# A change to a kernel

A Trainium2 kernel in raw Bass for eight cores. Each change is traced through the code before it is run; then its result is given, and at the end why.

## The inputs

From the reference program:

~~~python
kernel_name = 'mk_recurrent_d1_jaxref_1024_c9a68d'
def setup_inputs(seed: int = 0):
    np.random.seed(seed)
    _w = jnp.asarray
    def _L0_attn_setup():
        import jax, jax.numpy as jnp
        import numpy as np
        B, L, E, H, G, W, D = (2, 4096, 1024, 16, 2, 256, 64)
        def _rope(q, k, sin, cos):
            qe, qo = (q[..., ::2], q[..., 1::2])
            ke, ko = (k[..., ::2], k[..., 1::2])
            q_rot = jnp.concatenate([qe * cos - qo * sin, qe * sin + qo * cos], axis=-1)
            k_rot = jnp.concatenate([ke * cos - ko * sin, ke * sin + ko * cos], axis=-1)
            return (q_rot, k_rot)
        key = jax.random.key(seed)
        ks = jax.random.split(key, 8)
        kv_dim = E // (H // G)
        s = 0.02
        return {'x': jax.random.normal(ks[0], (B, L, E), jnp.float32), 'Wq1': jax.random.normal(ks[1], (E, E), jnp.float32) * s, 'Wq2': jax.random.normal(ks[2], (E, E), jnp.float32) * s, 'Wk1': jax.random.normal(ks[3], (E, kv_dim), jnp.float32) * s, 'Wk2': jax.random.normal(ks[4], (E, kv_dim), jnp.float32) * s, 'Wv': jax.random.normal(ks[5], (E, kv_dim), jnp.float32) * s, 'Wout': jax.random.normal(ks[6], (E, E), jnp.float32) * s, 'bout': jnp.zeros((E,), jnp.float32), 'lq1': jnp.full((D,), 0.1, jnp.float32), 'lk1': jnp.full((D,), 0.1, jnp.float32), 'lq2': jnp.full((D,), -0.1, jnp.float32), 'lk2': jnp.full((D,), -0.1, jnp.float32)}
    _L0_attn_in = _L0_attn_setup()
    def _L0_ffn_setup():
        import jax, jax.numpy as jnp
        import numpy as np
        DIM = 1024
        HIDDEN = 3072
        SCALE = 1.0 / 127.0
        def _dequant(w_int, dtype):
            return w_int.astype(dtype) * jnp.asarray(SCALE, dtype)
        key = jax.random.key(seed)
        k_x, k_g, k_u, k_d = jax.random.split(key, 4)
        x = jax.random.normal(k_x, (4, 2048, DIM), dtype=jnp.float32)
        w_gate = jax.random.randint(k_g, (HIDDEN, DIM), -127, 128, dtype=jnp.int32)
        w_up = jax.random.randint(k_u, (HIDDEN, DIM), -127, 128, dtype=jnp.int32)
        w_down = jax.random.randint(k_d, (DIM, HIDDEN), -127, 128, dtype=jnp.int32)
        return {'x': x, 'w_gate': w_gate, 'w_up': w_up, 'w_down': w_down}
    _L0_ffn_in = _L0_ffn_setup()
    _d = {
        "L0_attn_x": _L0_attn_in["x"],
        "L0_attn_Wq1": _L0_attn_in["Wq1"],
        "L0_attn_Wq2": _L0_attn_in["Wq2"],
        "L0_attn_Wk1": _L0_attn_in["Wk1"],
        "L0_attn_Wk2": _L0_attn_in["Wk2"],
        "L0_attn_Wv": _L0_attn_in["Wv"],
        "L0_attn_Wout": _L0_attn_in["Wout"],
        "L0_attn_bout": _L0_attn_in["bout"],
        "L0_attn_lq1": _L0_attn_in["lq1"],
        "L0_attn_lk1": _L0_attn_in["lk1"],
        "L0_attn_lq2": _L0_attn_in["lq2"],
        "L0_attn_lk2": _L0_attn_in["lk2"],
        "L0_ffn_w_gate": _L0_ffn_in["w_gate"],
        "L0_ffn_w_up": _L0_ffn_in["w_up"],
        "L0_ffn_w_down": _L0_ffn_in["w_down"],
    }
    _x0 = _d["L0_attn_x"]
    _d["L0_attn_x"] = jax.random.normal(jax.random.fold_in(jax.random.key(seed), 1), (2, 16384, 1024), dtype=_x0.dtype)
    del _x0
    return _d
~~~

## The kernel

This version passes the check below. Parts that the changes do not touch are left out, as marked.

~~~python
import numpy as np
from contextlib import ExitStack
import concourse.bass as bass
import concourse.mybir as mybir
from concourse.bass_utils import run_bass_kernel_spmd
F32 = mybir.dt.float32
BF16 = mybir.dt.bfloat16
I32 = mybir.dt.int32
AF = mybir.ActivationFunctionType
ALU = mybir.AluOpType
AX = mybir.AxisListType
B, L, E, H, G, W, D = 2, 16384, 1024, 16, 2, 256, 64
HID = 3072
# ... lines 14 to 16 left out
AW = 2176
ACH = AW // 128
HT = 512
NH = QPC // HT
NGRP = NH // 2
EPS = 1e-5
INV127 = 1.0 / 127.0
C_GATE = 0.5 * INV127
C_DOWN = 0.25 * INV127 ** 3
# ... lines 26 to 43 stand in the diff
NST = SPG * NGRP
NU = 256
NJ = 8 * NH
NEND = NST + 3
NA = 3
NG = 6
NX = 4
UNITS = []
for _s in range(NST):
    _u = sum(map(len, UNITS))
    UNITS.append(list(range(_u, min(_u + (2 if NM <= _s < SPG else 1), NU))))
assert sum(map(len, UNITS)) == NU
STEP_OF = {u: s for s, us in enumerate(UNITS) for u in us}
def _core_tables(qq):
    inv = np.exp(np.arange(0, D, 2, dtype=np.float64) * (-np.log(10000.0) / D))
    pos = (2048 * qq + np.arange(AW, dtype=np.float64))[None, :]
# ... lines 60 to 68 left out
    return (i // NM) * SPG + i % NM
def d_step(dd):
    return (dd // ND) * SPG + NM + dd % ND
def recip_step(v):
    return STEP_OF[2 * v + 1] + 1
def combine_step(u):
    r = recip_step(u // 2)
# ... lines 76 to 88 stand in the diff
    OUT_STEP.append(max(d_step(_j), value_step(8 * (_j // 8) + 7) + 1, OUT_STEP[-1] + 1 if _j else 0))
OUT_AT = {s: j for j, s in enumerate(OUT_STEP)}
assert len(VALUE_AT) == NU // 4 and max(OUT_STEP) < NST
LN_AT = {SPG * g + 45 + 2 * c: 8 * g + c for g in range(NGRP - 1) for c in range(8)}
SHARED = []
for _s in range(NEND):
    SHARED += [("op", OUT_AT[_s])] if _s in OUT_AT else []
    SHARED += [("av", VALUE_AT[_s])] if _s in VALUE_AT else []
TURN = {use: n for n, use in enumerate(SHARED)}
Q_AT = {STEP_OF[16 * (b - 2) + 8] + 2: b for b in range(2, ACH)}
def build_nc():
    nc = bass.Bass("TRN2", target_bir_lowering=False)
    ap = lambda name, shape, dt, kind: nc.dram_tensor(name, shape, dt, kind=kind).ap()
    x_attn = ap("x_attn", [AW, E], F32, "ExternalInput")
    x_ffn = ap("x_ffn", [QPC, E], F32, "ExternalInput")
    x_res = ap("x_res", [NJ * 128, HT], F32, "ExternalInput")
    wk_f = ap("wk_f", [128, 2048], F32, "ExternalInput")
    wv_f = ap("wv_f", [128, 1024], F32, "ExternalInput")
    wq_f = ap("wq_f", [NPS * 128, 2048], F32, "ExternalInput")
# ... lines 108 to 111 left out
    wd_i = ap("wd_i", [8 * 128, HID], I32, "ExternalInput")
    tcos = ap("tcos", [128, AW], F32, "ExternalInput")
    tsin = ap("tsin", [128, AW], F32, "ExternalInput")
# ... lines 115 to 117 left out
    scr_wd = ap("scr_wd", [8 * 128, HID], BF16, "Internal")
    scr_q = ap("scr_q", [ACH, 2, 128, 1024], BF16, "Internal")
    with ExitStack() as ctx:
        sb = lambda n, s, d: ctx.enter_context(nc.sbuf_tensor(n, s, d))
        mksem = lambda n: ctx.enter_context(nc.semaphore(n))
# ... lines 123 to 125 left out
        bcol = sb("bcol", [128, 8], F32)
        lamt = sb("lamt", [128, 8], F32)
        lamc = sb("lamc", [128, 8], F32)
        k_sb = [sb(f"k_sb{i}", [128, AW], BF16) for i in range(2)]
        v_tm = sb("v_tm", [128, ACH, 128], BF16)
        xn_fm = sb("xn_fm", [128, 8, 2 * HT], BF16)
        wgut = [sb(f"wgut{i}", [128, 16, 128], BF16) for i in range(NWB)]
        q_sb = [sb(f"q_sb{i}", [128, 2, 2, 4, 128], BF16) for i in range(2)]
        s_const = mksem("s_const")
        s_iden = mksem("s_iden")
# ... lines 136 to 147 stand in the diff
                    e.dma_start(out=q_sb[b % 2][r0:r0 + 32].rearrange("p i b s t -> p i (b s t)"),
                                in_=scr_q[b, half].rearrange("(i h r) x -> h r i x", i=2, h=2)[hh]
                                ).then_inc(s_qb[b % 2], 16)
        s_lv = mksem("s_lv")
        s_lm = mksem("s_lm")
        s_lr = mksem("s_lr")
        s_lb = mksem("s_lb")
        s_le = mksem("s_le")
        s_lc = mksem("s_lc")
        s_bo = mksem("s_bo")
        s_xa = [mksem(f"s_xa{i}") for i in range(4)]
        s_tab = [mksem(f"s_tab{i}") for i in range(NTB)]
        s_wk = mksem("s_wk")
        s_wks = mksem("s_wks")
        s_wq = [mksem(f"s_wq{i}") for i in range(NPS)]
# ... lines 163 to 170 left out
        s_axv = mksem("s_axv")
        s_pj = mksem("s_pj")
        s_r1 = mksem("s_r1")
        s_r2 = mksem("s_r2")
        s_q1 = mksem("s_q1")
        s_q2 = mksem("s_q2")
        s_pv = mksem("s_pv")
        s_vv = mksem("s_vv")
        with ExitStack() as c1:
# ... lines 180 to 185 stand in the diff
            wk_sb = sb1("wk_sb", [128, 8, 256], BF16)
            wv_sb = sb1("wv_sb", [128, 8, 128], BF16)
            wq_sb = sb1("wq_sb", [128, NPS, 8, 256], BF16)
            cos_sb = [sb1(f"cos_sb{i}", [128, TB[i][1]], F32) for i in range(NTB)]
# ... lines 190 to 196 stand in the diff
            ve = sb1("ve", [128, NCK], F32)
            rstd = sb1("rstd", [128, NCK], F32)
            abias = sb1("abias", [128, NCK], F32)
            lv_sb = sb1("lv_sb", [1, 256], F32)
            dots = sb1("dots", [1, 130], F32)
            bo_sb = sb1("bo_sb", [128, 8], F32)
            ps_e = [ps1(f"ps_e{i}", [128, 512], F32) for i in range(2)]
            ps_o = [ps1(f"ps_o{i}", [128, 512], F32) for i in range(2)]
            ps_x = [ps1(f"ps_x{i}", [128, 8, 128], BF16) for i in range(2)]
            ps_v = ps1("ps_v", [128, 512], F32)
            ps_lam = ps1("ps_lam", [128, 2], F32)
            def chunk_src(i):
                c = ORDER[i]
                if c < ACH:
                    return x_attn[c * 128:(c + 1) * 128, :]
                return x_ffn[(c - ACH) * 128:(c - ACH + 1) * 128, :]
# ... lines 213 to 225 stand in the diff
                    def rsqrt(i):
                        e.wait_ge(s_amv, i + 1)
                        e.tensor_tensor(ve[:, i:i + 1], mvb[:, i, 1:2], epsb[:], ALU.add).then_inc(s_ave, 1)
                        e.wait_ge(s_ave, i + 1)
# ... lines 230 to 267 stand in the diff
                        e.tensor_tensor(d2, cut(rt[2]), cut(rt[3]), ALU.add).then_inc(s_q2, 1)
                @blk.sync
                def _(e):
                    def load_x(i):
                        if i >= 4:
                            e.wait_ge(s_axe, i - 3)
                        e.dma_start(out=xa_f32[i % 4][:], in_=chunk_src(i)).then_inc(s_xa[i % 4], 16)
                    def load_tab(tb):
# ... lines 276 to 292 stand in the diff
                                r0 = g * 64 + half * 32
                                e.dma_start(out=k_sb[br][r0:r0 + 32, t0:t1],
# ... lines 295 to 320 stand in the diff
                        e.wait_ge(s_axe, i + 1)
                        if i >= 2:
                            e.wait_ge(s_axv, i - 1)
                        for k in range(8):
                            ins = e.transpose(ps_x[i % 2][:, k, :], xa_tm[i % 2][:, k * 128:(k + 1) * 128],
# ... lines 326 to 336 stand in the diff
                        for half, ps in ((0, ps_e), (1, ps_o)):
# ... lines 338 to 371 stand in the diff
                @blk.vector
                def _(e):
                    def stats(i):
                        buf = xa_f32[i % 4]
                        e.wait_ge(s_xa[i % 4], 16 * (i // 4 + 1))
                        e.bn_stats(bnb[:, i % 2, 0:6], buf[:, 0:512])
                        e.bn_stats(bnb[:, i % 2, 6:12], buf[:, 512:1024]).then_inc(s_ast, 1)
                        e.wait_ge(s_ast, i + 1)
                        e.bn_aggr(mvb[:, i, :], bnb[:, i % 2, :]).then_inc(s_amv, 1)
                    def shift(i):
# ... lines 382 to 390 stand in the diff
                        if pp >= 1:
                            e.wait_ge(s_q1, pp)
                        cs, sn = cos_sb[tb][:], sin_sb[tb][:]
                        pe, po = ps_e[pp % 2][:, 0:tn], ps_o[pp % 2][:, 0:tn]
                        e.tensor_tensor(rt[0][:, 0:tn], pe, cs, ALU.mult)
                        e.tensor_tensor(rt[1][:, 0:tn], po, sn, ALU.mult).then_inc(s_r1, 1)
                        if pp >= 1:
                            e.wait_ge(s_q2, pp)
                        e.tensor_tensor(rt[2][:, 0:tn], pe, sn, ALU.mult)
                        e.tensor_tensor(rt[3][:, 0:tn], po, cs, ALU.mult).then_inc(s_r2, 1)
# ... lines 401 to 405 left out
                    def evict_x(i):
                        e.wait_ge(s_axt, i + 1)
                        e.tensor_copy(chunk_dst(i), ps_x[i % 2][:]).then_inc(s_axv, 1)
                    for i in range(4):
                        stats(i)
                        if i >= 1:
                            shift(i - 1)
                        if i >= 2:
                            evict_x(i - 2)
                    shift(3)
                    evict_x(2)
# ... lines 417 to 432 stand in the diff
                                            ALU.mult).then_inc(s_lm, 1)
# ... lines 434 to 440 stand in the diff
                            e.wait_ge(s_lc, 1)
                            e.tensor_scalar(lamt[:, 5:6], lamt[:, 4:5], 0.8, None, ALU.add).then_inc(s_lc, 1)
                            e.wait_ge(s_lc, 2)
                            e.tensor_scalar(lamt[:, 6:7], lamt[:, 5:6], 0.1, 0.9,
                                            ALU.max, ALU.min).then_inc(s_lc, 1)
                            e.wait_ge(s_lc, 3)
                            for i in range(4):
                                ins = e.tensor_scalar(lamc[:, 2 * i + 1:2 * i + 2], lamt[:, 6:7], -1.0, None,
                                                      ALU.mult)
                                if i == 3:
                                    ins.then_inc(s_lamc, 1)
                @blk.scalar
                def _(e):
                    def normalise(i):
                        e.wait_ge(s_xa[i % 4], 16 * (i // 4 + 1))
                        e.wait_ge(s_abi, i + 1)
                        if i >= 2:
                            e.wait_ge(s_axt, i - 1)
                        e.activation(xa_tm[i % 2][:], xa_f32[i % 4][:], AF.Identity,
                                     bias=abias[:, i:i + 1], scale=rstd[:, i:i + 1]).then_inc(s_axe, 1)
                    def evict_x(i):
                        e.wait_ge(s_axt, i + 1)
                        e.activation(chunk_dst(i), ps_x[i % 2][:], AF.Identity,
# ... lines 464 to 488 stand in the diff
        s_wo = mksem("s_wo")
        s_x = mksem("s_x")
        s_xw = [mksem(f"s_xw{i}") for i in range(NX)]
        s_out = [mksem(f"s_out{i}") for i in range(NX)]
        s_st = mksem("s_st")
        s_mv = mksem("s_mv")
# ... lines 495 to 517 left out
        with ExitStack() as c2:
# ... lines 519 to 551 left out
            with nc.Block("main") as blk:
                @blk.gpsimd
                def _(e):
# ... lines 555 to 559 left out
                    def rsqrt(c):
                        e.wait_ge(s_mv, c + 1)
                        e.tensor_tensor(ve2[:], mvb2[:, 1:2], epsb[:], ALU.add).then_inc(s_ve, 1)
                        e.wait_ge(s_ve, c + 1)
                        if c >= 1:
                            e.wait_ge(s_xe, c)
                        e.tensor_tensor(rstd2[:], ve2[:], mhalf[:], ALU.pow).then_inc(s_rd, 1)
                    def signs(v):
# ... lines 568 to 570 left out
                        e.tensor_tensor(rl[:, v % 4, :], rz[:, v % 4, :], lamc[:], ALU.mult).then_inc(s_rl, 1)
                    def scale(u):
# ... lines 573 to 575 left out
                        e.tensor_tensor(p4, p4, rl[:, (u // 2) % 4, i:i + 4].unsqueeze(2).to_broadcast([128, 4, 256]),
                                        ALU.mult).then_inc(s_sc, 1)
                    def add_x(j):
                        e.wait_ge(s_pr, j + 1)
                        e.wait_ge(s_xw[j % NX], 16 * (j // NX + 1))
                        e.tensor_tensor(xw[j % NX][:], xw[j % NX][:], g_sb[j % NG][:], ALU.add).then_inc(s_os, 1)
                    for s in range(NEND):
# ... lines 583 to 591 stand in the diff
                                        in_=wout[128 * k:128 * k + 256, :].rearrange("(k p) n -> p k n", p=128)
                                        ).then_inc(s_wo, 16)
                        for v in RECIP_AT.get(s, []):
                            signs(v)
                            scale(2 * v)
                            scale(2 * v + 1)
                        if s - 1 in LN_AT:
                            rsqrt(LN_AT[s - 1])
# ... lines 600 to 602 left out
                def _(e):
# ... lines 604 to 614 left out
                    def load_down(dd):
                        ct = dd % 8
                        if dd < 8:
                            e.wait_ge(s_pd[ct], 16)
                        if dd >= NWD:
                            e.wait_ge(s_ga, d_step(dd - NWD) + 1)
                        e.dma_start(out=wd_sb[dd % NWD][:].rearrange("p k n -> p (k n)"),
                                    in_=scr_wd[ct * 128:(ct + 1) * 128, :]).then_inc(s_wd[dd % NWD], 16)
# ... lines 623 to 626 left out
                    def transpose_d(u):
                        qd, c = divmod(u, 4)
# ... lines 629 to 633 left out
                    def transpose_x(c):
# ... lines 635 to 637 left out
                        e.dma_start_transpose(out=xn_fm[:, :, (c % 8) * 128:(c % 8 + 1) * 128],
                                              in_=xn_tm[:]).then_inc(s_xv, 16)
                    def store(j):
                        e.wait_ge(s_os, j + 1)
                        e.dma_start(out=out[j * 128:(j + 1) * 128, :], in_=xw[j % NX][:]).then_inc(s_out[j % NX], 16)
                    for s in range(NEND):
                        if s < NM and s % 2 == 0:
                            store_tile(s // 2)
# ... lines 646 to 654 stand in the diff
                            load_down((s - 24) // 6)
                        if NM < s <= NST and not is_m(s - 1) and d_index(s - 1) + NWD < ND * NGRP:
                            load_down(d_index(s - 1) + NWD)
                        if s in Q_AT:
                            b = Q_AT[s]
                            e.wait_ge(s_s, 16 * (b - 2) + 8)
# ... lines 661 to 666 left out
                        for u in COMBINE_AT.get(s - 1, []):
# ... lines 668 to 677 left out
                def _(e):
                    def scores(u):
                        t, c = divmod(u, 8)
                        n, qt = divmod(t, 2)
                        b = n + qt
                        if u == 0 or u == 16 * 15:
                            e.wait_ge(s_kc[u // 240], 16 * 8)
# ... lines 685 to 688 left out
                        for p in range(2):
                            for h in range(2):
                                po = 64 * h
                                ins = e.matmul(ps_s[(2 * u + h) % 3][:, p, :],
# ... lines 693 to 695 left out
                                if p == 1 and h == 1:
                                    ins.then_inc(s_s, 1)
                    def bank_free(use):
# ... lines 699 to 701 left out
                        grp, r = divmod(w, 2 * NM + ND)
                        if r >= 2 * NM:
                            e.wait_ge(s_u, d_step(grp * ND + r - 2 * NM) + 1)
                        elif r % 2 == 0:
# ... lines 706 to 708 left out
                    def gate(i):
                        w, hf = divmod(i, 2)
# ... lines 711 to 715 left out
                        elif hf == 0:
                            e.wait_ge(s_w[w % NWB], 16 * ((w - 24) // NWB + 1))
                        bank_free(gate_use(i))
                        for k in range(8):
                            ins = e.matmul(ps_f[gate_use(i) % 3][:], wgut[w % NWB][:, k, :], half_of(xn_fm[:, k, :], hf),
                                           start=(k == 0), stop=(k == 7))
                            if k == 7:
                                ins.then_inc(s_ga, 1)
                    def up(i):
                        w, hf = divmod(i, 2)
                        bank_free(gate_use(i) + 1)
                        for k in range(8):
                            ins = e.matmul(ps_f[(gate_use(i) + 1) % 3][:], wgut[w % NWB][:, 8 + k, :],
                                           half_of(xn_fm[:, k, :], hf), start=(k == 0), stop=(k == 7))
                            if k == 7:
                                ins.then_inc(s_up, 1)
                    def down(dd, part):
                        grp, r = divmod(dd, ND)
                        hf = r // 8
                        if part == 0:
# ... lines 736 to 739 left out
                        elif r == 0:
                            e.wait_ge(s_h, NM * grp + 45)
                        for k in range(12 * part, 12 * part + 12):
# ... lines 743 to 746 left out
                            ins = e.matmul(ps_f[down_use(dd) % 3][:], wd_sb[dd % NWD][:, k, :],
                                           half_of(h_sb[:, k, :], hf), start=(k == 0), stop=(k == 23))
                            if k == 23:
                                ins.then_inc(s_ga, 1)
# ... lines 751 to 755 left out
                    def values(qd):
                        shared_free(("av", qd))
                        ps = ps_m[TURN["av", qd] % 2]
                        n = qd // 4
                        for c in range(4):
                            e.wait_ge(s_dt[c], 16 * (qd + 1))
                        for kb in range(2):
                            for g in range(2):
                                ins = e.matmul(ps[64 * g:64 * g + 64, :].rearrange("p (c t) -> p c t", t=128),
                                               v_tm[:, n + kb, 64 * g:64 * g + 64],
                                               dT_sb[qd % 2][:, :, 2 * g + kb, :],
                                               start=(kb == 0), stop=(kb == 1))
                                if kb == 1 and g == 1:
                                    ins.then_inc(s_av, 1)
                    def project_out(j):
                        hh, ct = divmod(j, 8)
# ... lines 772 to 775 left out
                        for k in range(8):
                            ins = e.matmul(ps_m[TURN["op", j] % 2][:], wout_sb[:, k, ct * 128:(ct + 1) * 128],
                                           a_sb[hh % NA][:, k, :], start=(k == 0), stop=(k == 7))
                            if k == 7:
                                ins.then_inc(s_ow, 1)
                    for s in range(NST):
# ... lines 782 to 796 left out
                        if s in VALUE_AT:
                            values(VALUE_AT[s])
                @blk.vector
                def _(e):
# ... lines 801 to 816 left out
                    def gate_out(j):
                        e.wait_ge(s_ow, j + 1)
                        e.wait_ge(s_u, d_step(j) + 1)
                        if j == 0:
                            e.wait_ge(s_bc, 1)
                        g = g_sb[j % NG][:]
                        e.scalar_tensor_tensor(g, ps_m[TURN["op", j] % 2][:], bcol[:, j % 8:j % 8 + 1], g,
                                               ALU.add, ALU.mult).then_inc(s_pr, 1)
                    def gate_in(s):
                        e.wait_ge(s_th, s + 1)
                        if is_m(s):
# ... lines 828 to 830 left out
                            e.scalar_tensor_tensor(u_sb[i % 2][:], tnh[s % 2][:], 1.0, ps_f[gate_use(i) % 3][:],
                                                   ALU.add, ALU.mult).then_inc(s_u, 1)
                        else:
# ... lines 834 to 836 left out
                            e.scalar_tensor_tensor(g_sb[dd % NG][:], tnh[s % 2][:], 1.0,
                                                   ps_f[down_use(dd) % 3][:], ALU.add, ALU.mult).then_inc(s_u, 1)
                    def hidden(i):
                        e.wait_ge(s_up, i + 1)
                        e.wait_ge(s_u, m_step(i) + 1)
                        e.tensor_tensor(half_of(h_sb[:, i % NM // 2, :], i % 2), ps_f[(gate_use(i) + 1) % 3][:],
                                        u_sb[i % 2][:], ALU.mult).then_inc(s_h, 1)
                    for s in range(NEND):
# ... lines 845 to 849 left out
                        if s - 2 in LN_AT:
                            c = LN_AT[s - 2]
                            e.wait_ge(s_rd, c + 1)
                            e.scalar_tensor_tensor(abias2[:], mvb2[:, 0:1], -1.0, rstd2[:],
                                                   ALU.mult, ALU.mult).then_inc(s_bi, 1)
# ... lines 855 to 858 left out
                        for v in RECIP_AT.get(s, []):
                            recips(v)
                        for u in COMBINE_AT.get(s, []):
# ... lines 862 to 872 left out
                def _(e):
                    def exps(u, h):
# ... lines 875 to 877 left out
                        for p in range(2):
                            i = 2 * h + p
                            zi = 4 * (u % 2) + i
                            ins = e.activation(p_sb[u % 4][:, h, p, :], ps_s[(2 * u + h) % 3][:, p, :], AF.Exp,
                                               bias=negm[:, u % 4, i:i + 1], scale=1.0,
                                               accum_out=zs[:, (u // 2) % 4, zi:zi + 1])
                            if p == 1:
                                ins.then_inc(s_p, 1)
                    def evict_a(qd):
                        t, ch = divmod(qd, 2)
                        hh, tt = divmod(t, 4)
# ... lines 889 to 891 left out
                        e.activation(a_sb[hh % NA][:, 4 * ch:4 * ch + 4, tt * 128:(tt + 1) * 128],
                                     ps_m[TURN["av", qd] % 2][:].rearrange("p (c t) -> p c t", t=128),
                                     AF.Identity, bias=zbias[:], scale=C_DOWN).then_inc(s_ae, 1)
                    def normalise(c):
                        e.wait_ge(s_bi, c + 1)
                        if c >= 1:
                            e.wait_ge(s_xv, 16 * c)
                        e.activation(xn_tm[:], xc[:], AF.Identity,
                                     bias=abias2[:], scale=rstd2[:]).then_inc(s_xe, 1)
                    def tanh(s):
# ... lines 902 to 905 left out
                        e.activation(tnh[s % 2][:], ps_f[use % 3][:], AF.Tanh, bias=zbias[:],
                                     scale=C_GATE if is_m(s) else C_DOWN).then_inc(s_th, 1)
                    for s in range(NST):
# ... lines 909 to 913 left out
                        if s - 2 in LN_AT:
                            normalise(LN_AT[s - 2])
# ... lines 916 to 929 left out
def make_in_maps(x, wq1, wq2, wk1, wk2, wv_, wout_, bout_, lvec, wg, wu, wd):
# ... lines 931 to 937 left out
    wk_f = _k_major(wk, even(range(4)) + odd(range(4)))
    wv_f = _k_major(wv_, list(range(128)))
# ... lines 940 to 942 left out
    for core in range(NCORE):
# ... lines 944 to 947 left out
        in_maps.append(dict(
            x_attn=np.ascontiguousarray(x[b, 2048 * qq:2048 * qq + AW, :]),
            x_ffn=xq, x_res=x_res,
            wq_f=wq_f, wk_f=wk_f, wv_f=wv_f, wout=wout_, bout=bout_,
            lvec=lvec, wgu_i=wgu, wd_i=wdt,
# ... lines 953 to 955 left out
def kernel(L0_attn_x, L0_attn_Wq1, L0_attn_Wq2, L0_attn_Wk1, L0_attn_Wk2,
# ... lines 957 to 968 left out
    res = run_bass_kernel_spmd(nc, in_maps, core_ids=list(range(NCORE)))
# ... lines 970 to 975 left out
~~~

## The check

Each version is built for the chip and then run in the instruction-level simulator with its race detector on. The run must end, and the outputs must be finite and agree with the reference within bounds. A version can fail by a data race, a semaphore race, a deadlock, NaN or inf, wrong values, a read of memory that it has not written, or a refusal by the build. The simulator fills memory that was never written with NaN and refuses most reads of bytes that still belong to an earlier tile. The race detector takes semaphore waits and drains, with what follows from them, as order. Queue order serves between TensorE's matmuls and transposes, except in the row-tile case below; on another engine it does not order a compute instruction's write after an earlier compute instruction's read, whatever the distance. It also counts as data races, when nothing orders them, two engines on one PSUM bank and 32-partition quadrant, reads included; two matmuls from different row tiles of one tiling mode into one bank and quadrant; and two Pool instructions in which different Q7 cores both read or both write the same 16 partitions, the cores being counted from each operand's start partition. A wait on an engine's compute instruction covers its earlier compute instructions. Most reads of SBUF or PSUM bytes last written under another tensor's name are refused, padding included.

## Change 1, to the kernel above

~~~diff
--- before.py
+++ after.py
@@ -26,18 +26,32 @@
 TB = [(0, 512), (512, 512), (1024, 512), (1536, 512), (2048, 128)]
 NTB = len(TB)
 NCK = ACH + 8
-ORDER = [*range(12), 17, 12, 13, 14, 15, 18, 19, 16, 20, 21, 22, 23, 24]
-SLOT = dict(zip(range(4, NCK), [2, 4, 6, 8, 10, 12, 14, 15, 17, 19, 20, 22, 23, 25, 26, 28, 29, 31, 32, 34, 35]))
+NPS = 8
+PAIRS = [(0, p) for p in range(4)] + [(1, p) for p in range(4)]
+PAIRS += [(tb, p) for p in range(4, 9) for tb in (0, 1)]
+PAIRS += [(tb, p) for p in range(9) for tb in (2, 4)]
+PAIRS += [(3, p) for p in range(9)]
+NPP = len(PAIRS)
+IDX = {pair: pp for pp, pair in enumerate(PAIRS)}
+ORDER = [*range(12), 16, 17, 18, 19, 12, 13, 14, 15, 20, 21, 22, 23, 24]
+SLOT = dict(zip(range(4, NCK), [2, 3, 3, 3, 8, 9, 11, 12, 13, 15, 16, 17, 20, 24, 28, 32, 36, 38, 39, 41, 42]))
 NEED = [max(ORDER.index(c) for c in range(t0 // 128, (t0 + tn) // 128)) + 1 for t0, tn in TB]
-NPS = 8
-NPP = 9 * NTB
+VALUES_AT = {16: 0, 18: 1, 34: 2, 36: 4, 44: 3}
+VALUE_ORDER = list(VALUES_AT.values())
+EVICT_V_AFTER = {14: 0, 15: 1, 19: 2, 20: 4}
+STORE_Q_AT = {10: (0, 0), 11: (1, 0), 18: (0, 1), 19: (1, 1), 28: (2, 0), 29: (4, 0), 36: (2, 1), 37: (4, 1), 42: (3, 0)}
+CAST_WD_AT = {6: 0, 10: 1, 14: 2, 19: 3, 25: 4}
 NWB = 3
 NWD = 3
-STATS_AT = {SLOT[i] - 4: i for i in range(5, NCK)}
-SHIFT_AT = {p + 1: i for p, i in STATS_AT.items()}
-XT_AT = {p: i for i, p in SLOT.items()}
-LOADX_AT = {max(SLOT[i] - 8, 0): i for i in range(7, NCK)}
-assert len(LOADX_AT) == NCK - 7
+def by_step(f, items):
+    at = {}
+    for i in items:
+        at.setdefault(f(i), []).append(i)
+    return at
+XT_AT = by_step(lambda i: SLOT[i], range(4, NCK))
+STATS_AT = by_step(lambda i: i - 3 if i < 8 else SLOT[i] - 3, range(4, NCK))
+SHIFT_AT = by_step(lambda i: min(i - 2, 4) if i < 8 else SLOT[i] - 2, range(4, NCK))
+LOADX_AT = by_step(lambda i: SLOT[i - 4] - 1, range(8, NCK))
 NM = 48
 ND = 16
 SPG = NM + ND
@@ -76,13 +90,8 @@
     return r + 2 if u % 2 and not NM <= r + 1 <= SPG + 1 else r + 1
 def value_step(qd):
     return combine_step(4 * qd + 3) + 2
-def by_step(f, n):
-    at = {}
-    for i in range(n):
-        at.setdefault(f(i), []).append(i)
-    return at
-RECIP_AT = by_step(recip_step, NU // 2)
-COMBINE_AT = by_step(combine_step, NU)
+RECIP_AT = by_step(recip_step, range(NU // 2))
+COMBINE_AT = by_step(combine_step, range(NU))
 VALUE_AT = {value_step(qd): qd for qd in range(NU // 4)}
 OUT_STEP = []
 for _j in range(NJ):
@@ -136,12 +145,16 @@
         s_lamc = mksem("s_lamc")
         s_kc = [mksem(f"s_kc{i}") for i in range(2)]
         s_bc = mksem("s_bc")
-        s_qs = [mksem(f"s_qs{i}") for i in range(NTB)]
+        s_qs = [[mksem(f"s_qs{i}{j}") for j in range(2)] for i in range(NTB)]
         s_cv = [mksem(f"s_cv{i}") for i in range(24)]
         s_pd = [mksem(f"s_pd{i}") for i in range(8)]
         s_qb = [mksem(f"s_qb{i}") for i in range(2)]
+        def cast_wd(e, ct):
+            e.dma_start(out=scr_wd[ct * 128:(ct + 1) * 128, :],
+                        in_=wd_i[ct * 128:(ct + 1) * 128, :]).then_inc(s_pd[ct], 16)
         def load_q(e, b):
-            e.wait_ge(s_qs[min(b // 4, NTB - 1)], 16 * 2)
+            for part in range(2):
+                e.wait_ge(s_qs[min(b // 4, NTB - 1)][part], 16 * 2)
             for hh in range(2):
                 for half in range(2):
                     r0 = hh * 64 + half * 32
@@ -180,6 +193,7 @@
             sb1 = lambda n, s, d: c1.enter_context(nc.sbuf_tensor(n, s, d))
             ps1 = lambda n, s, d: c1.enter_context(nc.psum_tensor(n, s, d))
             rst = [[sb1(f"rst{i}{h}", [128, 4, NPS, 128], BF16) for h in range(2)] for i in range(2)]
+            rst += [rst[0], rst[1], [sb1(f"rst4{h}", [128, 1, NPS, 128], BF16) for h in range(2)]]
             kst = [sb1(f"kst{h}", [128, AW], BF16) for h in range(2)]
             ident_sb = sb1("ident_sb", [128, 128], BF16)
             ones1 = sb1("ones1", [1, 128], F32)
@@ -190,7 +204,8 @@
             sin_sb = [sb1(f"sin_sb{i}", [128, TB[i][1]], F32) for i in range(NTB)]
             xa_f32 = [sb1(f"xa_f32_{i}", [128, E], F32) for i in range(4)]
             xa_tm = [sb1(f"xa_tm{i}", [128, E], BF16) for i in range(2)]
-            xna_fm = [sb1(f"xna_fm{i}", [128, 8, 512], BF16) for i in range(2)]
+            xna_fm = [sb1(f"xna_fm{i}", [128, 8, 512], BF16) for i in range(3)]
+            xna_fm += [xna_fm[0], sb1("xna_fm4", [128, 8, 128], BF16)]
             rt = [sb1(f"rt{i}", [128, 512], F32) for i in range(4)]
             bnb = sb1("bnb", [128, 2, 12], F32)
             mvb = sb1("mvb", [128, NCK, 2], F32)
@@ -213,13 +228,12 @@
             def chunk_dst(i):
                 c = ORDER[i]
                 j = c % 4 if c < ACH else c - ACH
-                buf = xna_fm[(c // 4) % 2] if c < ACH else xn_fm
+                buf = xna_fm[c // 4] if c < ACH else xn_fm
                 return buf[:, :, j * 128:j * 128 + 128]
             with nc.Block("proj") as blk:
                 @blk.gpsimd
                 def _(e):
                     e.dma_start(out=ident_sb[:], in_=iden).then_inc(s_iden, 16)
-                    e.dma_start(out=wk_sb[:].rearrange("p k n -> p (k n)"), in_=wk_f).then_inc(s_wk, 16)
                     def load_wq(t):
                         e.dma_start(out=wq_sb[:, t].rearrange("p k n -> p (k n)"),
                                     in_=wq_f[t * 128:(t + 1) * 128, :]).then_inc(s_wq[t], 16)
@@ -230,38 +244,40 @@
                         e.tensor_tensor(rstd[:, i:i + 1], ve[:, i:i + 1], mhalf[:],
                                         ALU.pow).then_inc(s_ars, 1)
                     e.wait_ge(s_const, 1)
-                    for i in range(5):
-                        rsqrt(i)
-                        if i in (1, 3, 4):
-                            load_wq(i // 2 if i < 4 else 2)
-                    e.wait_ge(s_bo, 16)
-                    e.tensor_scalar(bcol[:], bo_sb[:], C_DOWN, None, ALU.mult).then_inc(s_bc, 1)
+                    rsqrt(0)
+                    e.dma_start(out=wk_sb[:].rearrange("p k n -> p (k n)"), in_=wk_f).then_inc(s_wk, 16)
+                    rsqrt(1)
+                    rsqrt(2)
+                    load_wq(0)
+                    rsqrt(3)
+                    load_wq(1)
                     for pp in range(NPP):
-                        tb, p = divmod(pp, 9)
+                        tb, p = PAIRS[pp]
                         t0, tn = TB[tb]
-                        if pp in STATS_AT:
-                            rsqrt(STATS_AT[pp])
-                        if pp < NPS - 3:
-                            load_wq(pp + 3)
+                        for i in STATS_AT.get(pp, []):
+                            rsqrt(i)
+                        if pp % 2 == 0 and pp // 2 + 2 < NPS:
+                            load_wq(pp // 2 + 2)
                         if pp == 5:
                             e.dma_start(out=wv_sb[:].rearrange("p k n -> p (k n)"), in_=wv_f).then_inc(s_wv, 16)
-                        if 10 <= pp < 34 and pp % 3 == 1:
-                            ct = (pp - 10) // 3
-                            e.dma_start(out=scr_wd[ct * 128:(ct + 1) * 128, :],
-                                        in_=wd_i[ct * 128:(ct + 1) * 128, :]).then_inc(s_pd[ct], 16)
-                        if pp in (27, 30, 33):
-                            m = (pp - 27) // 3
+                        if pp == 9:
+                            e.wait_ge(s_bo, 16)
+                            e.tensor_scalar(bcol[:], bo_sb[:], C_DOWN, None, ALU.mult).then_inc(s_bc, 1)
+                        if pp in CAST_WD_AT:
+                            cast_wd(e, CAST_WD_AT[pp])
+                        if pp in (39, 41, 43):
+                            m = (pp - 39) // 2
                             e.dma_start(out=wgut[m][:].rearrange("p k n -> p (k n)"),
                                         in_=wgu_i[m * 128:(m + 1) * 128, :]).then_inc(s_cv[m], 16)
                         if p == 0:
                             d1, d2 = kst[0][:, t0:t0 + tn], kst[1][:, t0:t0 + tn]
                             cut = lambda a: a[:, 0:tn]
                         else:
-                            d1 = rst[tb % 2][0][:, 0:tn // 128, p - 1, :]
-                            d2 = rst[tb % 2][1][:, 0:tn // 128, p - 1, :]
+                            d1 = rst[tb][0][:, 0:tn // 128, p - 1, :]
+                            d2 = rst[tb][1][:, 0:tn // 128, p - 1, :]
                             cut = lambda a: a[:, 0:tn].rearrange("p (j t) -> p j t", t=128)
-                            if p == 1 and tb >= 2:
-                                e.wait_ge(s_qs[tb - 2], 16 * 2)
+                            if tb in (2, 3) and p % 4 == 1:
+                                e.wait_ge(s_qs[tb - 2][p // 4], 16 * 2)
                         e.wait_ge(s_r1, pp + 1)
                         e.tensor_tensor(d1, cut(rt[0]), cut(rt[1]), ALU.subtract).then_inc(s_q1, 1)
                         e.wait_ge(s_r2, pp + 1)
@@ -276,17 +292,17 @@
                         t0, tn = TB[tb]
                         e.dma_start(out=cos_sb[tb][:], in_=tcos[:, t0:t0 + tn]).then_inc(s_tab[tb], 16)
                         e.dma_start(out=sin_sb[tb][:], in_=tsin[:, t0:t0 + tn]).then_inc(s_tab[tb], 16)
-                    def store_q(tb):
+                    def store_q(tb, part):
                         b0, n = TB[tb][0] // 128, TB[tb][1] // 128
-                        e.wait_ge(s_q1, 9 * tb + 9)
-                        e.wait_ge(s_q2, 9 * tb + 9)
+                        e.wait_ge(s_q1, IDX[tb, 4 * part + 4] + 1)
+                        e.wait_ge(s_q2, IDX[tb, 4 * part + 4] + 1)
                         for half in range(2):
-                            e.dma_start(out=scr_q[b0:b0 + n, half].rearrange("j r x -> r j x"),
-                                        in_=rst[tb % 2][half][:, 0:n].rearrange("r j a t -> r j (a t)")
-                                        ).then_inc(s_qs[tb], 16)
+                            e.dma_start(out=scr_q[b0:b0 + n, half].rearrange("j r (a t) -> r j a t", t=128)
+                                        [:, :, 4 * part:4 * part + 4],
+                                        in_=rst[tb][half][:, 0:n, 4 * part:4 * part + 4, :]).then_inc(s_qs[tb][part], 16)
                     def copy_k(part, t0, t1, last):
-                        e.wait_ge(s_q1, 9 * last + 1)
-                        e.wait_ge(s_q2, 9 * last + 1)
+                        e.wait_ge(s_q1, last + 1)
+                        e.wait_ge(s_q2, last + 1)
                         for half in range(2):
                             for i in range(4):
                                 br, g = divmod(i, 2)
@@ -295,26 +311,31 @@
                                             in_=kst[half][32 * i:32 * i + 32, t0:t1]).then_inc(s_kc[part], 16)
                     for i in range(4):
                         load_x(i)
-                        if i == 1:
-                            load_tab(0)
+                    load_tab(0)
+                    for i in range(4, 8):
+                        load_x(i)
+                    load_tab(1)
                     e.dma_start(out=bo_sb[:], in_=bout).then_inc(s_bo, 16)
                     e.dma_start(out=lv_sb[:], in_=lvec).then_inc(s_lv, 16)
-                    for i in range(4, 7):
-                        load_x(i)
                     for pp in range(NPP):
-                        if pp in LOADX_AT:
-                            load_x(LOADX_AT[pp])
-                        if pp in (4, 11, 17, 18):
-                            load_tab({4: 1, 11: 2, 17: 3, 18: 4}[pp])
-                        if pp % 9 == 2 and pp >= 9:
-                            store_q(pp // 9 - 1)
-                        if pp == 16:
+                        for i in LOADX_AT.get(pp, []):
+                            load_x(i)
+                        if pp in (9, 11, 22):
+                            load_tab({9: 2, 11: 4, 22: 3}[pp])
+                        if pp in STORE_Q_AT:
+                            store_q(*STORE_Q_AT[pp])
+                        if pp == 21:
+                            copy_k(0, 0, 1536, IDX[2, 0])
+                        if pp == 23:
                             for b in range(2):
                                 load_q(e, b)
-                        if pp == 31:
-                            copy_k(0, 0, 2048, 3)
-                    copy_k(1, 2048, AW, 4)
-                    store_q(NTB - 1)
+                        if pp == 39:
+                            copy_k(1, 1536, AW, IDX[3, 0])
+                    for i in range(2):
+                        e.wait_ge(s_kc[i], 16 * 8)
+                        for tb in (2, 4):
+                            e.wait_ge(s_qs[tb][i], 16 * 2)
+                    store_q(3, 1)
                 @blk.tensor
                 def _(e):
                     def transposes(i):
@@ -326,11 +347,15 @@
                                               ident_sb[:])
                             if k == 7:
                                 ins.then_inc(s_axt, 1)
-                    def pair(tb, p):
-                        pp = 9 * tb + p
+                    def pair(pp):
+                        tb, p = PAIRS[pp]
                         tn = TB[tb][1]
-                        if tb == 0:
-                            e.wait_ge(s_wks if p == 0 else s_wq[p - 1], 1 if p == 0 else 16)
+                        if p == 0:
+                            e.wait_ge(s_axv, NEED[tb])
+                        if pp == 0:
+                            e.wait_ge(s_wks, 1)
+                        elif tb == 0:
+                            e.wait_ge(s_wq[p - 1], 16)
                         if pp >= 2:
                             e.wait_ge(s_r1, pp - 1)
                             e.wait_ge(s_r2, pp - 1)
@@ -338,34 +363,34 @@
                             for k in range(8):
                                 w = wk_sb[:, k, half * 128:half * 128 + 128] if p == 0 else \
                                     wq_sb[:, p - 1, k, half * 128:half * 128 + 128]
-                                ins = e.matmul(ps[pp % 2][:, 0:tn], w, xna_fm[tb % 2][:, k, 0:tn],
+                                ins = e.matmul(ps[pp % 2][:, 0:tn], w, xna_fm[tb][:, k, 0:tn],
                                                start=(k == 0), stop=(k == 7))
                                 if half == 1 and k == 7:
                                     ins.then_inc(s_pj, 1)
                     def values(tb):
-                        if tb == 0:
+                        vi = VALUE_ORDER.index(tb)
+                        if vi == 0:
                             e.wait_ge(s_wv, 16)
                         else:
-                            e.wait_ge(s_vv, tb)
+                            e.wait_ge(s_vv, vi)
                         nj = TB[tb][1] // 128
                         for j in range(nj):
                             for k in range(8):
                                 ins = e.matmul(ps_v[:, j * 128:(j + 1) * 128],
-                                               xna_fm[tb % 2][:, k, j * 128:(j + 1) * 128], wv_sb[:, k, :],
+                                               xna_fm[tb][:, k, j * 128:(j + 1) * 128], wv_sb[:, k, :],
                                                start=(k == 0), stop=(k == 7))
                                 if j == nj - 1 and k == 7:
                                     ins.then_inc(s_pv, 1)
                     e.wait_ge(s_iden, 16)
                     for i in range(4):
                         transposes(i)
-                    for tb in range(NTB):
-                        e.wait_ge(s_axv, NEED[tb])
-                        for p in range(9):
-                            pair(tb, p)
-                            if 9 * tb + p in XT_AT:
-                                transposes(XT_AT[9 * tb + p])
-                        values(tb)
-                        if tb == 0:
+                    for pp in range(NPP):
+                        pair(pp)
+                        for i in XT_AT.get(pp, []):
+                            transposes(i)
+                        if pp in VALUES_AT:
+                            values(VALUES_AT[pp])
+                        if pp == 16:
                             e.wait_ge(s_lr, 1)
                             e.matmul(ps_lam[:], ones1[:], dots[:, 128:130],
                                      start=True, stop=True).then_inc(s_lb, 1)
@@ -382,9 +407,9 @@
                         e.wait_ge(s_ars, i + 1)
                         e.scalar_tensor_tensor(abias[:, i:i + 1], mvb[:, i, 0:1], -1.0, rstd[:, i:i + 1],
                                                ALU.mult, ALU.mult).then_inc(s_abi, 1)
-                    def rope(tb, p):
-                        pp = 9 * tb + p
-                        t0, tn = TB[tb]
+                    def rope(pp):
+                        tb, p = PAIRS[pp]
+                        tn = TB[tb][1]
                         e.wait_ge(s_pj, pp + 1)
                         if p == 0:
                             e.wait_ge(s_tab[tb], 16 * 2)
@@ -417,16 +442,13 @@
                     e.wait_ge(s_wk, 16)
                     e.tensor_scalar(wk_sb[:], wk_sb[:], 0.125, None, ALU.mult).then_inc(s_wks, 1)
                     evict_x(3)
-                    stats(4)
-                    shift(4)
                     for pp in range(NPP):
-                        tb, p = divmod(pp, 9)
-                        if pp in STATS_AT:
-                            stats(STATS_AT[pp])
-                        if pp in SHIFT_AT:
-                            shift(SHIFT_AT[pp])
-                        rope(tb, p)
-                        if pp == 2:
+                        for i in STATS_AT.get(pp, []):
+                            stats(i)
+                        for i in SHIFT_AT.get(pp, []):
+                            shift(i)
+                        rope(pp)
+                        if pp == 7:
                             e.wait_ge(s_lv, 16)
                             e.tensor_tensor(dots[:, 0:64], lv_sb[:, 0:64], lv_sb[:, 64:128], ALU.mult)
                             e.tensor_tensor(dots[:, 64:128], lv_sb[:, 128:192], lv_sb[:, 192:256],
@@ -434,7 +456,7 @@
                             e.wait_ge(s_lm, 1)
                             e.tensor_reduce(dots[:, 128:129], dots[:, 0:64], AX.X, ALU.add)
                             e.tensor_reduce(dots[:, 129:130], dots[:, 64:128], AX.X, ALU.add).then_inc(s_lr, 1)
-                        if pp == 18:
+                        if pp == 22:
                             e.wait_ge(s_le, 1)
                             e.tensor_tensor(lamt[:, 4:5], lamt[:, 2:3], lamt[:, 3:4],
                                             ALU.subtract).then_inc(s_lc, 1)
@@ -464,25 +486,22 @@
                                      bias=zbias[:], scale=1.0).then_inc(s_axv, 1)
                     def evict_v(tb):
                         b0, n = TB[tb][0] // 128, TB[tb][1] // 128
-                        e.wait_ge(s_pv, tb + 1)
+                        e.wait_ge(s_pv, VALUE_ORDER.index(tb) + 1)
                         e.activation(v_tm[:, b0:b0 + n, :].rearrange("p j d -> p (j d)"),
                                      ps_v[:, 0:n * 128], AF.Identity, bias=zbias[:], scale=1.0).then_inc(s_vv, 1)
                     e.wait_ge(s_const, 1)
-                    for i in range(5):
-                        normalise(i)
-                    for pp in range(NPP):
-                        tb, p = divmod(pp, 9)
-                        if pp in SHIFT_AT:
-                            normalise(SHIFT_AT[pp])
-                        if pp - 1 in XT_AT:
-                            evict_x(XT_AT[pp - 1])
-                        if p == 1 and tb >= 1:
-                            evict_v(tb - 1)
-                        if pp == 11:
+                    for i in range(NCK + 1):
+                        if i < NCK:
+                            normalise(i)
+                        if i - 1 >= 4:
+                            evict_x(i - 1)
+                        if i - 1 in EVICT_V_AFTER:
+                            evict_v(EVICT_V_AFTER[i - 1])
+                        if i - 1 == 14:
                             e.wait_ge(s_lb, 1)
                             e.activation(lamt[:, 2:4], ps_lam[:], AF.Exp,
                                          bias=zbias[:], scale=1.0).then_inc(s_le, 1)
-                    evict_v(NTB - 1)
+                    evict_v(3)
         s_w = [mksem(f"s_w{i}") for i in range(NWB)]
         s_cs = [mksem(f"s_cs{i}") for i in range(NWB)]
         s_wd = [mksem(f"s_wd{i}") for i in range(NWD)]
@@ -583,9 +602,10 @@
                         if s < NM and s % 2 == 0 and NWB <= s // 2 + 2 < 24:
                             cast_tile(s // 2 + 2)
                         if s == 9:
-                            e.wait_ge(s_qs[NTB - 1], 16 * 2)
                             for i in range(2):
-                                e.wait_ge(s_kc[i], 16 * 8)
+                                e.wait_ge(s_qs[3][i], 16 * 2)
+                        if s in (3, 5, 7):
+                            cast_wd(e, 5 + (s - 3) // 2)
                         if s in (11, 17, 23, 29):
                             k = (s - 11) // 3
                             e.dma_start(out=wout_sb[:, k:k + 2, :],
@@ -646,9 +666,8 @@
                         if is_m(s) and s % 2 == 0 and 24 <= m_index(s) // 2 + 2 < 24 * NGRP:
                             load_tile(m_index(s) // 2 + 2)
                         if s == 14:
-                            e.wait_ge(s_qs[NTB - 1], 16 * 2)
                             for i in range(2):
-                                e.wait_ge(s_kc[i], 16 * 8)
+                                e.wait_ge(s_qs[3][i], 16 * 2)
                             for j in range(NX):
                                 load_xw(j)
                         if s in (24, 30, 36):
~~~

### Trace

**Step 1. Hunks in the diff's order.**
- Tables: `PAIRS`, `IDX`, `ORDER`, `SLOT`, `NEED`, and step maps that now hold lists.
- `s_qs` becomes `[tb][part]`; `cast_wd` is factored out; `load_q` waits on both parts.
- SBUF: `rst` aliases 0/1 for tb 2/3 and gains `rst4`; `xna_fm` has three buffers, index 3 aliasing index 0, plus `xna_fm4`.
- GpSimd: new rsqrt, weight-load and cast placement; rope destinations `rst[tb]`; new reuse waits.
- Sync: split `store_q`, moved `copy_k`, tail waits on `s_kc` and `s_qs`.
- TensorE: `pair(pp)` waits `s_axv` at `p == 0`; values at fixed steps.
- VectorE: stats and shift lists; `stats(4)` and `shift(4)` leave the prologue.
- ScalarE: the loop runs over chunks instead of steps.
- Main block: waits on `s_qs[3]`; three casts at s = 3, 5, 7.

**Step 2. Tables by hand.** `PAIRS` is 0-3 = (0,0..3); 4-7 = (1,0..3); 8-17 = p 4..8 alternating tb 0 and 1; 18-35 = p 0..8 alternating tb 2 and 4; 36-44 = (3,0..8). `NPP` is 45, as before.
`SLOT`: 4→2, 5→3, 6→3, 7→3, 8→8, 9→9, 10→11, 11→12, 12→13, ..., 24→42.
`NEED` is 4, 8, 12, 20, 13, since chunk 16 sits at position 12 and chunks 12..15 at 16..19.
`STATS_AT` steps: 4→1, 5→2, 6→3, 7→4, 8→5, 9→6. `SHIFT_AT` steps: 4→2, 5→3, 6→4, 7→4, 8→6, 9→7.

**Step 3. Does SBUF still fit?** Bytes per partition in the projection phase: rst 32768 + 4096, kst 8704, ident and ones 768, wk 4096, wv 2048, wq 32768, tables 17408, xa_f32 16384, xa_tm 4096, xna 24576 + 2048, rt 8192, small tiles 2172. That gives 160124. Printed persistent tiles: 96 + 8704 + 4352 + 16384 + 12288 + 8192 = 50016. The total is 210140, against about 212,800 usable (the Trainium skill gives 224 KiB less 16 KiB scratch). Lines 123 to 125 are left out; about 2,700 bytes remain for them and any padding. No refusal follows from the printed lines.

**Step 4. Aliased buffers.** Does chunk 12 overwrite `xna_fm[0]` while it is still read? It is position 16, transposed after pair 20. Its evict waits `s_axt` 17, whose transpose follows `values(0)` at pp 16 on the same TensorE queue. The reads are covered. For `rst[2]`, which is `rst[0]`, p = 1 waits `s_qs[0][0]` and p = 5 waits `s_qs[0][1]`; the stores cover slots 0..3 and 4..7. Closed by `if tb in (2, 3) and p % 4 == 1`.

**Step 5. Early cross-engine run, steps 0 to 3.** ScalarE normalises 0..3 while VectorE evicts 0..3, so `s_axv` reaches 4 and `pair(0)` starts. VectorE at pp 1 does `stats(4)`. GpSimd at pp 1 does `rsqrt(4)`, after its combine 0. VectorE at pp 2 does `shift(4)`. ScalarE `normalise(4)` follows, so TensorE's `transposes(4)` after pair 2 can run. `shift(5)` is at pp 3, and `shift(6)` and `shift(7)` are at pp 4, ahead of `rope(4)`; `rsqrt(7)` at GpSimd pp 4 needs only rope 3. So `transposes(5)`, `(6)` and `(7)` after pair 3 get their `s_axe`, with `evict_x(4)` and `evict_x(5)` freeing the `ps_x` buffers. TensorE reaches `pair(4)`.

**Step 6. What does `pair(4)` need?** `PAIRS[4]` is (1, 0), so p is 0 and `e.wait_ge(s_axv, NEED[tb])` waits for 8. The increments of `s_axv` are VectorE's evicts of 0..3 and ScalarE's evicts of 4 onwards, one each. The eighth is `evict_x(7)`.

**Step 7. When does ScalarE issue `evict_x(7)`?** The loop is `for i in range(NCK + 1)`, with `normalise(i)` first and `evict_x(i - 1)` after it. At i = 7 it does `normalise(7)` then `evict_x(6)`, bringing `s_axv` to 7. At i = 8 it does `normalise(8)` before `evict_x(7)`. `normalise(8)` has `e.wait_ge(s_abi, i + 1)`, that is 9. ScalarE's queue is strict FIFO in the Trainium skill, so the evict cannot pass that wait.

**Step 8. Who brings `s_abi` to 9?** Only VectorE's `shift(8)`, the ninth `.then_inc(s_abi, 1)`. `SHIFT_AT` puts it at `SLOT[8] - 2` = 6. VectorE's loop runs `rope(4)` and `rope(5)` before step 6. `rope(4)` begins with `e.wait_ge(s_pj, pp + 1)`, that is 5, and the fifth `s_pj` is `pair(4)`'s last matmul.

The ring is: `pair(4)` waits for `evict_x(7)`, which sits behind `normalise(8)`, which waits for `shift(8)`, which sits behind `rope(4)`, which waits for `pair(4)`.

Could it open elsewhere? `stats(8)` at step 5 is behind `rope(4)` too, so even `rsqrt(8)` lacks its input. No other printed line raises `s_axv`, `s_abi` or `s_pj`. The old code interleaved ScalarE by step, with evict at `XT_AT` step + 1 and normalise at `SHIFT_AT`; the new chunk order drops that relation.

**Step 9. Same test at the other groups.** tb 2 at pp 18 needs 12: `evict_x(11)` is behind `normalise(12)`, whose shift is at step 11. tb 4 at pp 19 needs 13: `shift(13)` is at step 13. tb 3 at pp 36 needs 20: `shift(20)` is at step 34. These three are open; only tb 1 closes a ring, because `SLOT` jumps from 3 to 8 there.

**Step 10. Remaining places, briefly.** `copy_k(0, 0, 1536, IDX[2, 0])` waits for pair 18 and so for tb 0, 1 and 2. The split `s_qs` gets two DMAs per part and every wait asks for the full 32. The casts moved to the main block still raise `s_pd[5..7]` once each, and `load_down` waits on them; with the first load at step 24 they are issued by step 7. No earlier fault appears in these.

**Step 11. Weighing.** The ring of steps 6 to 8 depends on no timing: it closes on every schedule, at the fifth projection pair, before any store of the result. Nothing printed points to a build refusal or a race ahead of it. The forecast is that TensorE, VectorE, ScalarE and then GpSimd and Sync stop for ever in the projection block.

Verdict before the run: it deadlocks (chance of passing: 3 in 100).

### Result

The version deadlocked.

~~~text
DeadlockException: Deadlock detected!
simulate(): machine quiescent with 5 timeline(s) still parked — deadlock:
  Core 0: ACT waits for DVE, DVE waits for PE, PE waits for ACT.
  Core 0: ACT is stuck at I-2270 (EventSemaphore, just before kernel.py:481): s_abi (Sem181) is 8 and must be >= 9. DVE I-1829 (TensorScalarPtr, kernel.py:408) would add 1, but comes 26 instructions after I-1803, where DVE is stuck; 16 more instructions would add to it.
  Core 0: DVE is stuck at I-1803 (EventSemaphore, just before kernel.py:420): s_pj (Sem185) is 4 and must be >= 5. PE I-661 (Matmult, kernel.py:366) would add 1, but comes 18 instructions after I-643, where PE is stuck; 40 more instructions would add to it.
  Core 0: PE is stuck at I-643 (EventSemaphore, just before kernel.py:366): s_axv (Sem184) is 7 and must be >= 8. ACT I-2274 (Activation, kernel.py:485) would add 1, but comes 4 instructions after I-2270, where ACT is stuck; 17 more instructions would add to it.
  Core 0: SP is stuck at I-379 (EventSemaphore, just before kernel.py:290): s_axe (Sem182) is 8 and must be >= 9. ACT I-2272 (Activation, kernel.py:481) would add 1, but comes 2 instructions after I-2270, where ACT is stuck; 16 more instructions would add to it.
  Core 0: PL is stuck at I-101 (EventSemaphore, just before kernel.py:282): s_r1 (Sem186) is 4 and must be >= 5. DVE I-1807 (TensorTensor, kernel.py:421) would add 1, but comes 4 instructions after I-1803, where DVE is stuck; 40 more instructions would add to it.
~~~

## Trying a fix

Steps 6 to 8 found this ring: PE has `s_axv` at 7 of 8, ACT has `s_abi` at 8 of 9, and DVE has `s_pj` at 4 of 5. A repair must issue `evict_x(7)` before `normalise(8)`. Swapping both calls inside the chunk loop does so for every group, leaving tables untouched.

~~~diff
--- before.py
+++ after.py
@@ -492,8 +492,8 @@
                     e.wait_ge(s_const, 1)
                     for i in range(NCK + 1):
+                        if i - 1 >= 4:
+                            evict_x(i - 1)
                         if i < NCK:
                             normalise(i)
-                        if i - 1 >= 4:
-                            evict_x(i - 1)
                         if i - 1 in EVICT_V_AFTER:
                             evict_v(EVICT_V_AFTER[i - 1])
~~~

`evict_x(7)` now needs only `transposes(7)`, after pair 3, so `s_axv` reaches 8 and `pair(4)` starts. The new order makes `normalise(i)` wait for `transposes(i - 1)`, which TensorE always issues before `transposes(i)`; loads and later shifts keep slack. The value evictions stay where they were. What remains is a fault hidden behind the ring, most likely in the main block, where the last query store overlaps reused SBUF whose tiles are left out. Chance of passing: 77 in 100.

The patched version passed the check.

The pass in the simulator confirms that the ring is gone; the patched version was not run on a chip. The patch cures it but adds more order than needed: by step 9, `evict_x(7)` ahead of `normalise(8)` alone would open the ring, while every `normalise(i)` from 5 on now waits for `evict_x(i - 1)`. That gives up the overlap with `transposes(i - 1)`. The statement that a repair must issue `evict_x(7)` before `normalise(8)` is too strong: bringing `stats(8)`, `rsqrt(8)` and `shift(8)` ahead of the waits for pair 4 on VectorE and GpSimd would also open this ring (not run). The forecast's fear about the last query store rested on left-out tiles, and no such fault showed.

## Why change 1 failed

The rule is a wait cycle over in-order queues: the code gives the waits, and the Trainium skill calls ScalarE and VectorE strict FIFO and names unsatisfiable semaphore waits as a cause of hangs. A chip would hang too (not run).

In the earlier passing kernel tb 1 began at step 9. VectorE issued `shift(8)` at step 7 and `shift(9)` at step 9, both before `rope(9)`, so the normalisations ahead of `evict_x(7)` on ScalarE never needed that group's first pair.

The trace in hindsight. The forecast was right, and steps 6 to 8 decided it. Step 9, that tb 1 alone closes a ring, still follows from the code. The pass settles, for the simulator, the points of steps 3, 4 and 10: space, the `xna_fm` and `rst` aliases, and the split `s_qs`. Step 3 rested partly on left-out declarations, as it said. The trace named no second fault, and the patched version showed none.

To carry over. When a change reorders the instructions of any engine or moves a wait, follow each wait it affects to the in-order queue of the engine that signals it. Check that neither the signalling instruction nor an earlier one there needs, directly or through other queues, something that is issued only after that wait.
